# A change to a kernel

A Trainium2 kernel in raw Bass for eight cores. Each change is traced through the code before it is run; then its result is given, and at the end why.

## The inputs

From the reference program:

~~~python
kernel_name = 'mk_seq_preln_d1_jaxref_1024_a85ac7'
def setup_inputs(seed: int = 0):
    np.random.seed(seed)
    _w = jnp.asarray
    def _L0_attn_setup():
        import jax, jax.numpy as jnp
        import numpy as np
        N_HEAD = 16
        key = jax.random.key(seed)
        ks = jax.random.split(key, 5)
        B, T, C = (4, 1024, 1024)
        d = C // N_HEAD
        x = jax.random.normal(ks[0], (B, T, C), dtype=jnp.float32)
        w_attn = jax.random.normal(ks[1], (C, 3 * C), dtype=jnp.float32) * 0.02
        w_proj = jax.random.normal(ks[2], (C, C), dtype=jnp.float32) * 0.02
        embk = 0.02 * jax.random.normal(ks[3], (T, d), dtype=jnp.float32)
        embv = 0.02 * jax.random.normal(ks[4], (T, d), dtype=jnp.float32)
        return {'x': x, 'w_attn': w_attn, 'w_proj': w_proj, 'embk': embk, 'embv': embv}
    _L0_attn_in = _L0_attn_setup()
    def _L0_ffn_setup():
        import jax, jax.numpy as jnp
        import numpy as np
        B, S, D, H, E = (4, 2048, 1024, 2048, 8)
        key = jax.random.key(seed)
        ks = jax.random.split(key, 8)
        scale = 0.02
        return {'x': jax.random.normal(ks[0], (B, S, D), dtype=jnp.float32), 'Wr': jax.random.normal(ks[1], (D, E), dtype=jnp.float32) * scale, 'br': jnp.zeros((E,), dtype=jnp.float32), 'W1': jax.random.normal(ks[2], (E, D, H), dtype=jnp.float32) * scale, 'b1': jnp.zeros((E, H), dtype=jnp.float32), 'W2': jax.random.normal(ks[3], (E, H, D), dtype=jnp.float32) * scale, 'b2': jnp.zeros((E, D), dtype=jnp.float32)}
    _L0_ffn_in = _L0_ffn_setup()
    _d = {
        "L0_attn_x": _L0_attn_in["x"],
        "L0_attn_w_attn": _L0_attn_in["w_attn"],
        "L0_attn_w_proj": _L0_attn_in["w_proj"],
        "L0_attn_embk": _L0_attn_in["embk"],
        "L0_attn_embv": _L0_attn_in["embv"],
        "L0_ffn_Wr": _L0_ffn_in["Wr"],
        "L0_ffn_br": _L0_ffn_in["br"],
        "L0_ffn_W1": _L0_ffn_in["W1"],
        "L0_ffn_b1": _L0_ffn_in["b1"],
        "L0_ffn_W2": _L0_ffn_in["W2"],
        "L0_ffn_b2": _L0_ffn_in["b2"],
    }
    _x0 = _d["L0_attn_x"]
    _d["L0_attn_x"] = jax.random.normal(jax.random.fold_in(jax.random.key(seed), 1), (8, 2048, 1024), dtype=_x0.dtype)
    del _x0
    return _d
~~~

## The kernel

This version passes the check below. Parts that the changes do not touch are left out, as marked.

~~~python
import numpy as np
import ml_dtypes
import concourse.bass as bass
import concourse.mybir as mybir
from concourse.bass_utils import run_bass_kernel_spmd
from concourse.bass import AP
from contextlib import ExitStack
F32 = mybir.dt.float32
U32 = mybir.dt.uint32
I32 = mybir.dt.int32
BF16 = mybir.dt.bfloat16
AF = mybir.ActivationFunctionType
ALU = mybir.AluOpType
AXX = mybir.AxisListType.X
T = 2048
C = 1024
NT = 16
HD = 2048
NE = 8
NEGBIG = -1.0e30
NV = 256
NU = 128
ND = 1024
NK = 1152
WR = 1280
PAD = 384
NSLOT = 8
R_AHEAD = 9
Y_LAG = 8
REL = 2
NB = 15
NA = 8
XW = 1040
OUT = 1 << 20
NCONST = 14 * 16
NCROW = 8 + 7 + 64 + NB
WP = 4
FP = 16
class Ring:
    def __init__(self, size):
        self.at = {}
        self.uses = [0] * size
        self.n = 0
    def take(self, key):
        k = self.n % len(self.uses)
        self.n += 1
        self.at[key] = (k, self.uses[k])
        self.uses[k] += 1
def first_key(i):
    return max(0, (i - 8) * 128)
def chunks(n):
    return [(c, min(c + 512, n)) for c in range(0, n, 512)]
def projection_order():
    order = [("xtr", t, 0) for t in range(4)]
    for g in range(4):
        groups = [("q", g, p) for p in range(8)] + [("k", g, p) for p in range(8)] + [("v", g, s) for s in range(8)]
        for n, group in enumerate(groups):
            order.append(group)
            if g < 3 and n in (3, 8, 13, 18):
                order.append(("xtr", 4 * g + 4 + (n - 3) // 5, 0))
    return order
def distances(i):
    return min(i + 1, 8) * 128
def attention_order():
    order = [("r", v, c) for v in range(R_AHEAD) for c in range(len(chunks(distances(v // 16))))]
# ... lines 66 to 112 left out
def build():
    nc = bass.Bass("TRN2", target_bir_lowering=False)
    x_in = nc.dram_tensor("x", [T, C], F32, kind="ExternalInput").ap()
    w_attn = nc.dram_tensor("w_attn", [C, 3 * C], F32, kind="ExternalInput").ap()
    w_proj = nc.dram_tensor("w_proj", [C, C], F32, kind="ExternalInput").ap()
    ekr_in = nc.dram_tensor("ekr", [64, ND], F32, kind="ExternalInput").ap()
    evr_in = nc.dram_tensor("evr", [ND, 64], F32, kind="ExternalInput").ap()
    wr_in = nc.dram_tensor("wr", [128, 64], F32, kind="ExternalInput").ap()
    br_in = nc.dram_tensor("br", [1, NE], F32, kind="ExternalInput").ap()
    w1_in = nc.dram_tensor("w1", [NE * 128, 8 * HD], F32, kind="ExternalInput").ap()
    b1_in = nc.dram_tensor("b1", [NE * 128, 16], F32, kind="ExternalInput").ap()
    w2_in = nc.dram_tensor("w2", [NE * 128, 16 * C], F32, kind="ExternalInput").ap()
    b2_in = nc.dram_tensor("b2", [NE, C], F32, kind="ExternalInput").ap()
    eye_bf = nc.dram_tensor("eye_bf", [128, 128], BF16, kind="ExternalInput").ap()
    crow_in = nc.dram_tensor("crow", [1, NCROW], F32, kind="ExternalInput").ap()
    pcol_in = nc.dram_tensor("pcol", [128, 2], F32, kind="ExternalInput").ap()
    tokid_in = nc.dram_tensor("tokid", [128, NT], I32, kind="ExternalInput").ap()
    upper_in = nc.dram_tensor("upper", [128, 128], BF16, kind="ExternalInput").ap()
    y_out = nc.dram_tensor("y", [T, C], F32, kind="ExternalOutput").ap()
    xs_w = nc.dram_tensor("xs", [NB * 256, XW // 2], I32, kind="Internal").ap()
    xs = xs_w.bitcast(BF16)
    btab = nc.dram_tensor("btab", [40, C], BF16, kind="Internal").ap()
    x_spill = nc.dram_tensor("x_spill", [T, C], F32, kind="Internal").ap()
    rs = nc.dram_tensor("rs", [NSLOT * 2 * 128, WR], BF16, kind="Internal").ap()
    bm = nc.dram_tensor("bm", [NSLOT * 2 * 128, WR], BF16, kind="Internal").ap()
# ... lines 138 to 146 left out
        elif kind in ("q", "v", "r"):
            rbanks.take((kind, a, b))
        elif kind == "xtr":
            tbanks.take((kind, a))
        elif kind == "t":
            tbanks.take((kind, a))
            grp_no[a] = len(grp_no)
        elif kind in ("yt", "xt"):
            tbanks.take((kind, a))
        elif kind == "proj":
            for dc in range(2):
                banks.take((kind, a, dc))
        elif kind == "lg":
            banks.take((kind, a))
    bank_of = {key: (k, use) for key, (k, use) in banks.at.items()}
    bank_of.update({key: (2 + k, use) for key, (k, use) in rbanks.at.items()})
    with ExitStack() as gctx:
        E = gctx.enter_context
        def sem(name):
            return E(nc.semaphore(name))
        eye_sb = E(nc.sbuf_tensor("eye_sb", [128, 128], BF16))
        upper_sb = E(nc.sbuf_tensor("upper_sb", [128, 128], BF16))
        onesm_sb = E(nc.sbuf_tensor("onesm_sb", [128, 128], BF16))
        crow_sb = E(nc.sbuf_tensor("crow_sb", [128, NCROW], F32))
        pcol_sb = E(nc.sbuf_tensor("pcol_sb", [128, 2], F32))
        tokid_sb = E(nc.sbuf_tensor("tokid_sb", [128, NT], I32))
        br_sb = E(nc.sbuf_tensor("br_sb", [128, NE], F32))
        wr_sb = E(nc.sbuf_tensor("wr_sb", [128, 64], BF16))
        b1a_sb = E(nc.sbuf_tensor("b1a_sb", [128, NE * 16], F32))
        ekr_sb = E(nc.sbuf_tensor("ekr_sb", [128, ND], BF16))
        evf_sb = E(nc.sbuf_tensor("evf_sb", [128, 64], F32))
        st_sb = E(nc.sbuf_tensor("st_sb", [128, 64], F32))
        cst_sb = E(nc.sbuf_tensor("cst_sb", [128, 8], F32))
        mx_sb = E(nc.sbuf_tensor("mx_sb", [128, 2 * 16], F32))
        sum_sb = E(nc.sbuf_tensor("sum_sb", [128, 2 * 16], F32))
        ysc_sb = E(nc.sbuf_tensor("ysc_sb", [128, 2 * 16], F32))
        lg_sb = E(nc.sbuf_tensor("lg_sb", [128, 128], F32))
        xt_sb = E(nc.sbuf_tensor("xt_sb", [128, 2 * C], F32))
        s_const = sem("s_const")
        s_ms = sem("s_ms")
        s_fill = sem("s_fill")
        s_neg = sem("s_neg")
        s_zero = sem("s_zero")
        s_xsz = sem("s_xsz")
        s_x = [sem(f"s_x{k}") for k in range(2)]
        s_st = sem("s_st")
        s_rs = sem("s_rs")
        s_xn = sem("s_xn")
        s_wq = [sem(f"s_wq{k}") for k in range(3)]
        s_full = [sem(f"s_full{k}") for k in range(4)]
        s_free = [sem(f"s_free{k}") for k in range(4)]
        s_tfull = [sem(f"s_tfull{k}") for k in range(2)]
        s_tfree = [sem(f"s_tfree{k}") for k in range(2)]
        s_rw = [sem(f"s_rw{k}") for k in range(4)]
        s_rd = [sem(f"s_rd{k}") for k in range(3)]
        s_tab = sem("s_tab")
        s_exp = sem("s_exp")
        s_pw = [sem(f"s_pw{k}") for k in range(4)]
        s_bt = [sem(f"s_bt{k}") for k in range(3)]
        s_av = sem("s_av")
        s_ysd = sem("s_ysd")
        s_ys = sem("s_ys")
        s_wp = sem("s_wp")
        s_xq = [sem(f"s_xq{k}") for k in range(2)]
        s_spill = [sem(f"s_spill{k}") for k in range(2)]
        s_xn2 = sem("s_xn2")
        s_btab = sem("s_btab")
        s_bst = sem("s_bst")
        s_bld = sem("s_bld")
        s_rt = sem("s_rt")
        s_rexp = sem("s_rexp")
        s_rank = sem("s_rank")
        s_scat = sem("s_scat")
        s_wf = [sem(f"s_wf{k}") for k in range(4)]
        s_w1 = [sem(f"s_w1{k}") for k in range(2)]
        s_w2 = [sem(f"s_w2{k}") for k in range(2)]
        s_b1 = sem("s_b1")
        s_xr = [sem(f"s_xr{k}") for k in range(3)]
        s_xt = sem("s_xt")
        s_xb = sem("s_xb")
        s_meta = sem("s_meta")
        s_xg = [sem(f"s_xg{k}") for k in range(3)]
        s_h = sem("s_h")
        s_relu = sem("s_relu")
        s_o = sem("s_o")
        s_ev = sem("s_ev")
        s_y = [sem(f"s_y{k}") for k in range(3)]
        with ExitStack() as actx:
            A = actx.enter_context
            q_sb = A(nc.sbuf_tensor("q_sb", [128, NT * XW], BF16))
            pt_sb = A(nc.sbuf_tensor("pt_sb", [128, 3 * 1024], BF16))
            neg_sb = A(nc.sbuf_tensor("neg_sb", [128, 128], BF16))
            evr_sb = A(nc.sbuf_tensor("evr_sb", [128, 8 * 64], BF16))
            gap_sb = A(nc.sbuf_tensor("gap_sb", [128, 128], BF16))
            k_sb = A(nc.sbuf_tensor("k_sb", [128, 8 * T], BF16))
            v_sb = A(nc.sbuf_tensor("v_sb", [128, 16 * C], BF16))
            with ExitStack() as p1:
                B = p1.enter_context
                xnT = B(nc.sbuf_tensor("xnT", [128, 2 * 8 * 512], BF16))
                wqkv_sb = B(nc.sbuf_tensor("wqkv_sb", [128, 8 * 3072], BF16))
                xn_sb = B(nc.sbuf_tensor("xn_sb", [128, 2 * C], BF16))
                zero_sb = B(nc.sbuf_tensor("zero_sb", [128, WR // 2], BF16))
                fill_sb = B(nc.sbuf_tensor("fill_sb", [128, XW], BF16))
                btab_sb = B(nc.sbuf_tensor("btab_sb", [40, C], BF16))
                bt32_sb = B(nc.sbuf_tensor("bt32_sb", [40, C], F32))
            rel_sb = A(nc.sbuf_tensor("rel_sb", [128, 6 * (PAD + NK)], BF16))
            prv_sb = A(nc.sbuf_tensor("prv_sb", [128, 4 * ND], BF16))
            s_sb = A(nc.sbuf_tensor("s_sb", [128, 2 * T], F32))
            p_sb = A(nc.sbuf_tensor("p_sb", [128, 2 * 2 * T], BF16))
            bt_sb = A(nc.sbuf_tensor("bt_sb", [128, 6 * ND], BF16))
            wproj_sb = A(nc.sbuf_tensor("wproj_sb", [128, 8 * C], BF16))
            y_sb = A(nc.sbuf_tensor("y_sb", [128, C], BF16))
            yT_sb = A(nc.sbuf_tensor("yT_sb", [128, C], BF16))
            ps_s = [A(nc.psum_tensor(f"ps_s{k}", [128, 512], F32)) for k in range(4)]
            ps_t = [A(nc.psum_tensor(f"ps_t{k}", [128, 1024], BF16)) for k in range(2)]
            ps_y = [A(nc.psum_tensor(f"ps_y{k}", [128, 512], F32)) for k in range(2)]
        with ExitStack() as fctx:
            A = fctx.enter_context
            hT_sb = A(nc.sbuf_tensor("hT_sb", [128, 2 * 4096], BF16))
            xg_sb = A(nc.sbuf_tensor("xg_sb", [128, 3 * 2 * C], F32))
            w_sb = A(nc.sbuf_tensor("w_sb", [128, 2 * 32768], BF16))
            ohx_sb = A(nc.sbuf_tensor("ohx_sb", [40, NB * 128], BF16))
            bias_sb = A(nc.sbuf_tensor("bias_sb", [40, C], BF16))
            b1_sb = A(nc.sbuf_tensor("b1_sb", [128, NB * 16], F32))
            xb_sb = A(nc.sbuf_tensor("xb_sb", [128, 2 * C], BF16))
            xr_sb = A(nc.sbuf_tensor("xr_sb", [128, 3 * 2 * C], BF16))
            meta_sb = A(nc.sbuf_tensor("meta_sb", [128, NB * 4], I32))
            dp_sb = A(nc.sbuf_tensor("dp_sb", [128, 256], F32))
            oh_sb = A(nc.sbuf_tensor("oh_sb", [128, 128], BF16))
            r16_sb = A(nc.sbuf_tensor("r16_sb", [128, 5 * 16], F32))
            r8_sb = A(nc.sbuf_tensor("r8_sb", [128, 4 * 8], F32))
            cmp_sb = A(nc.sbuf_tensor("cmp_sb", [128, 8 * 23], F32))
            eb_sb = A(nc.sbuf_tensor("eb_sb", [128, 3 * NB], F32))
            pos_sb = A(nc.sbuf_tensor("pos_sb", [128, NT], U32))
            widx_sb = A(nc.sbuf_tensor("widx_sb", [128, NB], U32))
        steps = [n // 2 if n % 2 == 0 else NB - 1 - n // 2 for n in range(NB)]
        last_group = max(grp_no, key=grp_no.get)
        N_MS = 10
        N_NEG = NSLOT * 2 * 16
        q_f = q_sb[:].bitcast(F32).tensor
        q_i = q_sb[:].bitcast(I32).tensor
        def xt(i):
            return xt_sb[:, (i % 2) * C:(i % 2 + 1) * C]
        def xn(i):
            return xn_sb[:, (i % 2) * C:(i % 2 + 1) * C]
        ekr32 = v_sb[:, 0:2 * ND].bitcast(F32)
        evr32 = v_sb[:, 2 * ND:2 * ND + 1024].bitcast(F32)
        def xn2(i):
            return q_sb[:, i * XW:i * XW + C]
        def qT(v):
            i, h = divmod(v, 16)
            return q_sb[64 * (h % 2):64 * (h % 2) + 64, i * XW + h // 2 * 128:i * XW + (h // 2 + 1) * 128]
        def kT(v, a, b):
            h = v % 16
            return k_sb[64 * (h % 2):64 * (h % 2) + 64, h // 2 * T + a:h // 2 * T + b]
        def rel(v, a, b):
            o = v % 6 * (PAD + NK) + PAD
            return rel_sb[:, o + a:o + b]
        def prv(v, a, b):
            o = v % 4 * ND
            return prv_sb[:, o + a:o + b]
        def pw(v, a, b):
            o = v % 4 * T
            return p_sb[:, o + a:o + b]
        def group(key):
            v, g = key
            i = v // 16
            if g == REL:
                return bt_sb[:, v % 6 * ND:v % 6 * ND + distances(i)]
            return pw(v, g * 1024, min((g + 1) * 1024, (i + 1) * 128))
        def sums(v):
            o = v // 16 % 2 * 16 + v % 16
            return sum_sb[:, o:o + 1]
        def neg_max(v, n):
            o = v % 4 * 8 + n
            return mx_sb[:, o:o + 1]
        def key_chunks(v):
            return chunks((v // 16 + 1) * 128)
        def count(u, ring, by=16):
            return by * (u // ring + 1)
        def w1(q, k0, k1):
            return w_sb[:, q * 32768 + k0 * HD:q * 32768 + k1 * HD]
        def w2(q, m0, m1):
            return w_sb[:, q * 32768 + 16384 + m0 * C:q * 32768 + 16384 + m1 * C]
        def xb(n):
            return xb_sb[:]
        def xr(n):
            return xr_sb[:, (n % 3) * 2 * C:(n % 3 + 1) * 2 * C]
        def xbank(n, half):
            return ps_s[(10 * n + half) % 4][:].bitcast(BF16)
        def hbank(n, m):
            return ps_s[(10 * n + 2 + m // 2) % 4][:, m % 2 * 256:m % 2 * 256 + 256]
        def uses_done(eng, uses):
            n, rest = divmod(uses, 10)
            if rest <= 2:
                eng.wait_ge(s_xb, 2 * n + rest)
            else:
                eng.wait_ge(s_relu, 16 * n + 2 * (rest - 2))
        def hT(n, m):
            return hT_sb[:, (n % 2) * 4096 + m * 256:(n % 2) * 4096 + (m + 1) * 256]
        def xg(n, half):
            o = (n % 3 * 2 + half) * C
            return xg_sb[:, o:o + C]
        def meta_gate(n, half):
            o = (steps[n] * 2 + half) * 2
            return meta_sb[:, o:o + 1].bitcast(F32)
        def meta_token(n, half):
            o = (steps[n] * 2 + half) * 2
            return meta_sb[:, o + 1:o + 2].bitcast(U32)
        d_sb, pr_sb = dp_sb[:, 0:128], dp_sb[:, 128:256]
        def per_tile(t):
            return t.rearrange("p (i e) -> p i e", e=8)
        def spread_e(t16):
            return AP(t16.tensor, t16.offset, [t16.ap[0], [1, NT], [0, 8]])
        def spread_i(t8):
            return AP(t8.tensor, t8.offset, [t8.ap[0], [0, NT], [1, 8]])
        iota8 = crow_sb[:, 0:8]
        thr7 = crow_sb[:, 8:15]
        low88 = crow_sb[:, 15:79]
        bidx = crow_sb[:, 79:79 + NB]
        mx16, sum16, gate16, v16, pos16 = [r16_sb[:, k * 16:(k + 1) * 16] for k in range(5)]
        nb8, end8, s8, n8 = [r8_sb[:, k * 8:(k + 1) * 8] for k in range(4)]
        eb, same, wf = [eb_sb[:, k * NB:(k + 1) * NB] for k in range(3)]
        ps_rank = ps_y[1]
        ps_o = [ps_t[0][:].bitcast(F32), ps_t[1][:].bitcast(F32), ps_y[0][:], ps_y[1][:]]
        def bank_done(eng, key):
            k, use = bank_of[key]
            eng.wait_ge(s_free[k], use + 1)
        def bank_ready(eng, key):
            k, use = bank_of[key]
            eng.wait_ge(s_full[k], use + 1)
            return k
        def tbank_ready(eng, key):
            k, use = tbanks.at[key]
            eng.wait_ge(s_tfull[k], use + 1)
            return k
        def first_stage_over(eng):
            bank_ready(eng, ("v", 3, 7))
            eng.wait_ge(s_neg, 2 * N_NEG)
            eng.wait_ge(s_zero, N_NEG)
            eng.wait_ge(s_xsz, 16 * 2 * NB)
            eng.wait_ge(s_bst, 16)
        def sync_prog(sp):
            for t in range(NT):
                if t >= 2:
                    sp.wait_ge(s_xn, t - 1)
                sp.dma_start(out=xt(t), in_=x_in[t * 128:(t + 1) * 128, :]).then_inc(s_x[t % 2], 16)
            sp.wait_ge(s_ms, N_MS)
            for n in range(NSLOT * 2):
                sp.dma_start(out=rs[n * 128:(n + 1) * 128, 128 + ND:WR], in_=neg_sb[:]).then_inc(s_neg, 16)
                sp.dma_start(out=rs[n * 128:(n + 1) * 128, 0:128], in_=zero_sb[:, 0:128]).then_inc(s_neg, 16)
            for n in range(NSLOT * 2):
                sp.dma_start(out=bm[n * 128:(n + 1) * 128, 0:128], in_=zero_sb[:, 0:128]).then_inc(s_zero, 16)
            sp.wait_ge(s_fill, 2)
            for b in range(2 * NB):
                sp.dma_start(out=xs_w[b * 128:(b + 1) * 128, :], in_=fill_sb[:].bitcast(I32)).then_inc(s_xsz, 16)
            for kind, u, b in stage2:
                i = u // 8 if kind in ("rw", "rd", "pw", "bt") else u
                if kind in ("rw", "rd", "pw", "bt"):
                    lo, n = first_key(i), (i + 1) * 128
                    nn, nd = n - lo, distances(i)
                    slot = (u % NSLOT) * 2 * 128 * WR
                    dram_skew = [[WR - 1, 128], [128 * WR, 2], [1, nn]]
                if kind == "rw":
                    for v in (2 * u, 2 * u + 1):
                        for c in range(len(chunks(nd))):
                            bank_done(sp, ("r", v, c))
                    if u >= NSLOT:
                        sp.wait_ge(s_rd[(u - NSLOT) % 3], count(u - NSLOT, 3))
                    sp.dma_start(out=AP(rs.tensor, slot + 128 + ND - nd, [[WR, 128], [128 * WR, 2], [1, nd]]),
                                 in_=AP(prv_sb[:].tensor, (u % 2) * 2 * ND, [[4 * ND, 128], [ND, 2], [1, nd]])
                                 ).then_inc(s_rw[u % 4], 16)
                elif kind == "rd":
                    sp.wait_ge(s_rw[u % 4], count(u, 4))
                    if u == 0:
                        sp.wait_ge(s_neg, 2 * N_NEG)
                    if u >= 3:
                        for v in (2 * u - 6, 2 * u - 5):
                            bank_done(sp, ("qk", v, len(key_chunks(v)) - 1))
                    sp.dma_start(out=AP(rel_sb[:].tensor, (u % 3) * 2 * (PAD + NK) + PAD,
                                        [[6 * (PAD + NK), 128], [PAD + NK, 2], [1, nn]]),
                                 in_=AP(rs.tensor, slot + WR - 1 - nn, dram_skew)).then_inc(s_rd[u % 3], 16)
                elif kind == "pw":
                    sp.wait_ge(s_exp, 2 * u + 2)
                    if u == 0:
                        sp.wait_ge(s_zero, N_NEG)
                    if u >= NSLOT:
                        sp.wait_ge(s_bt[(u - NSLOT) % 3], count(u - NSLOT, 3))
                    sp.dma_start(out=AP(bm.tensor, slot + 128, [[WR, 128], [128 * WR, 2], [1, nn]]),
                                 in_=AP(p_sb[:].tensor, (u % 2) * 2 * T + lo, [[4 * T, 128], [T, 2], [1, nn]])
                                 ).then_inc(s_pw[u % 4], 16)
                elif kind == "bt":
                    sp.wait_ge(s_pw[u % 4], count(u, 4))
                    if u >= 3:
                        tbank_ready(sp, ("t", (2 * u - 5, REL)))
                    sp.dma_start(out=AP(bt_sb[:].tensor, (u % 3) * 2 * ND, [[6 * ND, 128], [ND, 2], [1, nd]]),
                                 in_=AP(bm.tensor, slot + 1 + nn - nd, [[WR + 1, 128], [128 * WR, 2], [1, nd]])
                                 ).then_inc(s_bt[u % 3], 16)
                elif kind == "xl":
                    if i >= 2:
# ... lines 447 to 468 left out
        def scalar_prog(act):
            act.wait_ge(s_ms, N_MS)
            def norm_scale(n):
                o = (n % 2) * 32
                act.wait_ge(s_st, 3 * (n + 1))
                act.activation(st_sb[:, o + 16:o + 17], st_sb[:, o + 14:o + 15], AF.Ln, bias=cst_sb[:, 0:1]).then_inc(s_rs, 1)
                act.wait_ge(s_rs, 2 * n + 1)
                act.activation(st_sb[:, o + 15:o + 16], st_sb[:, o + 16:o + 17], AF.Exp, bias=cst_sb[:, 2:3],
                               scale=cst_sb[:, 1:2]).then_inc(s_rs, 1)
# ... lines 478 to 534 left out
            def copy_rows(n):
                for half in range(2):
                    act.wait_ge(s_xt, 2 * n + half + 1)
                    if n >= 1:
                        act.wait_ge(s_h, 16 * n)
                    act.copy(xb(n).rearrange("p (k t) -> p k t", k=8)[:, :, half * 128:(half + 1) * 128],
                             xbank(n, half).rearrange("p (k t) -> p k t", k=8)).then_inc(s_xb, 1)
            act.wait_ge(s_b1, 2 * NE - 1)
            copy_rows(0)
            for n in range(NB):
# ... lines 545 to 551 left out
                if n + 1 < NB:
                    copy_rows(n + 1)
        def copy_group(eng, copy, key):
            n = grp_no[key]
            w = group(key).shape[1]
            k = tbank_ready(eng, ("t", key))
            if n >= 3:
                eng.wait_ge(s_av, n - 2)
            copy(pt_sb[:, (n % 3) * 1024:(n % 3) * 1024 + w], ps_t[k][:, 0:w]).then_inc(s_tfree[k], 1)
        def vector_prog(dve):
# ... lines 562 to 574 left out
            def norm_stats(n, src):
                o = (n % 2) * 32
                dve.bn_stats(st_sb[:, o:o + 6], src[:, 0:512]).then_inc(s_st, 1)
                dve.bn_stats(st_sb[:, o + 6:o + 12], src[:, 512:1024]).then_inc(s_st, 1)
                dve.wait_ge(s_st, 3 * n + 2)
                dve.bn_aggr(st_sb[:, o + 13:o + 15], st_sb[:, o:o + 12]).then_inc(s_st, 1)
            def norm_tile(t):
                o = (t % 2) * 32
                dve.wait_ge(s_x[t % 2], 16 * (t // 2 + 1))
                norm_stats(t, xt(t))
                dve.wait_ge(s_rs, 2 * t + 2)
                if t >= 2:
                    tbank_ready(dve, ("xtr", t - 2))
                dve.tensor_scalar(xn(t), xt(t), st_sb[:, o + 13:o + 14], st_sb[:, o + 15:o + 16],
                                  ALU.subtract, ALU.mult).then_inc(s_xn, 1)
# ... lines 590 to 609 left out
            for kind, u, b in stage2:
                if kind == "qk":
# ... lines 612 to 628 left out
                    dve.tensor_tensor_reduce(s_sb[:, u % 2 * T + a:u % 2 * T + e], ps_s[k][:, 0:e - a], bias, -1.0,
                                             3.0e38 if b == 0 else neg_max(u, b - 1), ALU.add, ALU.min,
                                             neg_max(u, b)).then_inc(s_free[k], 1)
                elif kind == "t" and grp_no[u] % 3 != 2:
# ... lines 633 to 666 left out
            dve.wait_ge(s_rt, 1)
            dve.tensor_reduce(mx16, per_tile(lg_sb[:]), axis=AXX, op=ALU.max).then_inc(s_rt, 1)
            dve.wait_ge(s_rt, 2)
            dve.tensor_tensor(per_tile(d_sb), per_tile(lg_sb[:]), spread_e(mx16), ALU.subtract).then_inc(s_rt, 1)
            dve.wait_ge(s_rt, 3)
            dve.scalar_tensor_tensor(per_tile(lg_sb[:]), per_tile(d_sb), 0.0, spread_i(iota8), ALU.is_ge, ALU.mult).then_inc(s_rt, 1)
            dve.wait_ge(s_rt, 4)
            dve.tensor_reduce(v16, per_tile(lg_sb[:]), axis=AXX, op=ALU.min).then_inc(s_rt, 1)
            dve.wait_ge(s_rt, 5)
            dve.tensor_tensor(per_tile(oh_sb[:]), spread_i(iota8), spread_e(v16), ALU.is_equal).then_inc(s_rt, 1)
# ... lines 677 to 748 left out
        def tensor_prog(pe):
            def bank_free(key):
                k, use = bank_of[key]
                if use > 0:
                    pe.wait_ge(s_free[k], use)
                return k
            def tbank_free(key):
                k, use = tbanks.at[key]
                if use > 0:
                    pe.wait_ge(s_tfree[k], use)
                return k
            def transposes(key, src, n):
                k = tbank_free(key)
                for cb in range(n):
                    ins = pe.transpose(ps_t[k][:, cb * 128:(cb + 1) * 128], src[:, cb * 128:(cb + 1) * 128], eye_sb[:])
                ins.then_inc(s_tfull[k], 1)
# ... lines 765 to 799 left out
                              start=True, stop=True).then_inc(s_full[k], 1)
                elif kind == "qk":
                    a, e = key_chunks(u)[b]
                    k = bank_free(("qk", u, b))
                    pe.matmul(ps_s[k][:, 0:e - a], qT(u), kT(u, a, e), start=True, stop=True).then_inc(s_full[k], 1)
                elif kind == "t":
                    v, g = u
                    if g == REL:
                        pe.wait_ge(s_bt[v // 2 % 3], count(v // 2, 3))
                    else:
                        pe.wait_ge(s_exp, v + 1)
                    transposes(("t", u), group(u), group(u).shape[1] // 128)
                elif kind == "av":
                    v, g = u
                    i, h = divmod(v, 16)
                    tk, use = tbanks.at[("t", u)]
                    pe.wait_ge(s_tfree[tk], use + 1)
                    opens = h % 8 == 0 and g == 0
                    if opens and i >= 1:
                        pe.wait_ge(s_ys, 2 * (i - 1) + h // 8 + 1)
                    o = (grp_no[u] % 3) * 1024
                    nt = group(u).shape[1] // 128
                    for j in range(nt):
                        if g == REL:
                            val = evr_sb[:, (8 - nt + j) * 64:(9 - nt + j) * 64]
                        else:
                            val = v_sb[:, (8 * g + j) * C + h * 64:(8 * g + j) * C + (h + 1) * 64]
                        ins = pe.matmul(ps_y[h // 8][:, (h % 8) * 64:(h % 8 + 1) * 64], pt_sb[:, o + j * 128:o + (j + 1) * 128],
                                        val, start=(opens and j == 0), stop=(g == REL and h % 8 == 7 and j == nt - 1),
                                        skip_group_check=True)
                    ins.then_inc(s_av, 1)
                elif kind == "yt":
                    pe.wait_ge(s_ys, 2 * u + 2)
                    transposes(("yt", u), y_sb[:], 8)
                elif kind == "proj":
                    tk, use = tbanks.at[("yt", u)]
                    pe.wait_ge(s_tfree[tk], use + 1)
                    if u == 0:
                        pe.wait_ge(s_wp, 128)
                    for dc in range(2):
                        k = bank_free(("proj", u, dc))
                        for kk in range(8):
                            ins = pe.matmul(ps_s[k][:], yT_sb[:, kk * 128:(kk + 1) * 128],
                                            wproj_sb[:, kk * C + dc * 512:kk * C + (dc + 1) * 512],
                                            start=(kk == 0), stop=(kk == 7))
                        ins.then_inc(s_full[k], 1)
                elif kind == "xt":
                    pe.wait_ge(s_xn2, u + 1)
                    transposes(("xt", u), xn2(u), 8)
                elif kind == "lg":
                    tk, use = tbanks.at[("xt", u)]
                    pe.wait_ge(s_tfree[tk], use + 1)
                    k = bank_free(("lg", u))
                    for kk in range(8):
                        ins = pe.matmul(ps_s[k][:, 0:8], yT_sb[:, kk * 128:(kk + 1) * 128], wr_sb[:, kk * 8:(kk + 1) * 8],
                                        start=(kk == 0), stop=(kk == 7))
                    ins.then_inc(s_full[k], 1)
            pe.wait_ge(s_rt, 6)
            pe.matmul(ps_rank[:, 0:128], upper_sb[:], oh_sb[:], start=True, stop=False, skip_group_check=True)
            for d in range(1, 17):
                ins = pe.matmul(ps_rank[:, d * 8:136], onesm_sb[:], oh_sb[:, 0:(17 - d) * 8],
                                start=False, stop=(d == 16), skip_group_check=True)
            ins.then_inc(s_rank, 1)
            def first_loaded(j):
                for k in range(4):
                    pe.wait_ge(s_wf[k], FP * 4 * (j + 1))
            def onehot(n):
                b = steps[n]
                return ohx_sb[:, b * 128:(b + 1) * 128]
            def second(n):
                q = n % 2
                if n < 2:
                    first_loaded(2 * n + 1)
                else:
                    pe.wait_ge(s_w2[q], 16 * WP * (n // 2))
                pe.wait_ge(s_relu, 16 * n + 16)
                for half in range(2):
                    for dc in range(2):
                        if n >= 1:
                            pe.wait_ge(s_ev, 4 * (n - 1) + 2 * half + dc + 1)
                        for m in range(16):
                            pe.matmul(ps_o[2 * half + dc], hT(n, m)[:, half * 128:(half + 1) * 128],
                                      w2(q, m, m + 1)[:, dc * 512:(dc + 1) * 512], start=(m == 0), stop=False)
                        pe.matmul(ps_o[2 * half + dc], onehot(n), bias_sb[:, dc * 512:(dc + 1) * 512],
                                  start=False, stop=True).then_inc(s_o, 1)
            pe.wait_ge(s_rt, 30)
            pe.wait_ge(s_bld, 16)
            for k in range(2):
                pe.wait_ge(s_free[k], banks.uses[k])
                pe.wait_ge(s_free[2 + k], rbanks.uses[k])
            def rows(n):
                pe.wait_ge(s_xr[n % 3], 16 * (n // 3 + 1))
                for half in range(2):
                    if 10 * n + half >= 4:
                        uses_done(pe, 10 * n + half - 3)
                    for cb in range(8):
                        ins = pe.transpose(xbank(n, half)[:, cb * 128:(cb + 1) * 128],
                                           xr(n)[:, half * C + cb * 128:half * C + (cb + 1) * 128], eye_sb[:])
                    ins.then_inc(s_xt, 1)
            rows(0)
            for n in range(NB):
                q = n % 2
                if n in (1, 2):
                    second(n - 1)
                if n < 2:
                    first_loaded(2 * n)
                else:
                    pe.wait_ge(s_w1[q], 16 * WP * (n // 2))
                pe.wait_ge(s_xb, 2 * n + 2)
                for m in range(16):
                    if m % 2 == 0 and 10 * n + m // 2 >= 2:
                        uses_done(pe, 10 * n + 2 + m // 2 - 3)
                    for kk in range(8):
                        ins = pe.matmul(hbank(n, m),
                                        w1(q, kk, kk + 1)[:, m * 128:(m + 1) * 128],
                                        xb(n)[:, kk * 256:(kk + 1) * 256], start=(kk == 0), stop=(kk == 7))
                    ins.then_inc(s_h, 1)
                if n + 1 < NB:
                    rows(n + 1)
                if n >= 3:
                    second(n - 1)
            second(NB - 1)
        def gpsimd_prog(gp):
            gp.dma_start(out=eye_sb[:], in_=eye_bf).then_inc(s_const, 16)
            gp.dma_start(out=ekr32[0:64, :], in_=ekr_in).then_inc(s_const, 16)
            gp.dma_start(out=ekr32[64:128, :], in_=ekr_in).then_inc(s_const, 16)
            for j in range(3):
                for k in range(8):
                    gp.dma_start(out=wqkv_sb[:, k * 3072 + j * C:k * 3072 + (j + 1) * C],
                                 in_=w_attn[k * 128:(k + 1) * 128, j * C:(j + 1) * C]).then_inc(s_wq[j], 16)
                if j == 0:
                    gp.dma_start(out=evr32.rearrange("p (n d) -> p n d", d=64),
                                 in_=evr_in.rearrange("(n p) d -> p n d", p=128)).then_inc(s_const, 16)
                    gp.dma_start(out=evf_sb[:], in_=AP(evr_in.tensor, 0, [[0, 128], [1, 64]])).then_inc(s_const, 16)
                    gp.dma_start(out=upper_sb[:], in_=upper_in).then_inc(s_const, 16)
                    gp.dma_start(out=crow_sb[:], in_=AP(crow_in.tensor, 0, [[0, 128], [1, NCROW]])).then_inc(s_const, 16)
                    gp.dma_start(out=pcol_sb[:], in_=pcol_in).then_inc(s_const, 16)
                    gp.dma_start(out=tokid_sb[:], in_=tokid_in).then_inc(s_const, 16)
                    gp.dma_start(out=br_sb[:], in_=AP(br_in.tensor, 0, [[0, 128], [1, NE]])).then_inc(s_const, 16)
                    gp.dma_start(out=wr_sb[:], in_=wr_in).then_inc(s_const, 16)
                    gp.dma_start(out=b1a_sb[:].rearrange("p (e m) -> p e m", m=16),
                                 in_=b1_in.rearrange("(e p) m -> p e m", p=128)).then_inc(s_const, 16)
                    for r in (0, 32):
                        gp.dma_start(out=bt32_sb[r:r + 8, :], in_=b2_in).then_inc(s_const, 16)
            gp.memset(btab_sb[:], 0.0).then_inc(s_btab, 1)
            gp.wait_ge(s_btab, 1)
            gp.wait_ge(s_const, NCONST)
            gp.tensor_copy(btab_sb[0:8, :], bt32_sb[0:8, :]).then_inc(s_btab, 1)
            gp.tensor_copy(btab_sb[32:40, :], bt32_sb[32:40, :]).then_inc(s_btab, 1)
            gp.wait_ge(s_btab, 3)
            gp.tensor_tensor(bt32_sb[32:40, :], bt32_sb[32:40, :], btab_sb[32:40, :], ALU.subtract).then_inc(s_btab, 1)
            gp.wait_ge(s_btab, 4)
            gp.tensor_copy(btab_sb[32:40, :], bt32_sb[32:40, :]).then_inc(s_btab, 1)
            gp.wait_ge(s_btab, 5)
            gp.dma_start(out=btab, in_=btab_sb[:]).then_inc(s_bst, 16)
            first_stage_over(gp)
            for k in range(8):
                gp.dma_start(out=wproj_sb[:, k * C:(k + 1) * C], in_=w_proj[k * 128:(k + 1) * 128, :]).then_inc(s_wp, 16)
            def first_weights(j, e, k0=0, k1=FP):
                w_in, cols = (w1_in, w1(j // 2, 0, 8)) if j % 2 == 0 else (w2_in, w2(j // 2, 0, 16))
                for k in range(k0, k1):
                    if j > 0 or k >= 4:
                        gp.wait_ge(s_wf[k % 4], FP * 4 * j + 16 * (k // 4))
                    w = 16384 // FP
                    gp.dma_start(out=cols[:, k * w:(k + 1) * w], in_=w_in[e * 128:(e + 1) * 128, k * w:(k + 1) * w]
                                 ).then_inc(s_wf[k % 4], 16)
            bank_ready(gp, ("qk", NV - 1, len(key_chunks(NV - 1)) - 1))
            first_weights(0, 0)
            gp.wait_ge(s_av, grp_no[NV - 1, 1] + 1)
            first_weights(1, 0)
            reg_sorted = gp.to_reg(NB * 256 - 1)
            reg_expert = gp.to_reg(NE * 128 - 1)
            reg_token = gp.to_reg(T - 1)
            gp.wait_ge(s_xsz, 16 * 2 * NB)
            gp.wait_ge(s_rt, 22)
            for i in range(NT):
                if i % 2 == 1:
                    first_weights(2, NE - 1, i // 2, i // 2 + 1)
                gp.indirect_dma_start(xs_w, bass.IndirectOffsetOnAxis(pos_sb[:, i:i + 1], 0),
                                      q_sb[:, i * XW:(i + 1) * XW].bitcast(I32), None,
                                      bounds_check=reg_sorted, oob_is_err=False).then_inc(s_scat, 16)
            def weights1(n):
                b = steps[n]
                for k in range(WP):
                    gp.indirect_dma_start(w1(n % 2, 8 // WP * k, 8 // WP * (k + 1)), None, w1_in,
                                          bass.IndirectOffsetOnAxis(widx_sb[:, b:b + 1], 0), element_offset=16384 // WP * k,
                                          bounds_check=reg_expert, oob_is_err=False).then_inc(s_w1[n % 2], 16)
            def weights2(n):
                b = steps[n]
                for k in range(WP):
                    gp.indirect_dma_start(w2(n % 2, 16 // WP * k, 16 // WP * (k + 1)), None, w2_in,
                                          bass.IndirectOffsetOnAxis(widx_sb[:, b:b + 1], 0), element_offset=16384 // WP * k,
                                          bounds_check=reg_expert, oob_is_err=False).then_inc(s_w2[n % 2], 16)
            def rows_out(n):
                for half in range(2):
                    gp.wait_ge(s_ev, 4 * n + 2 * half + 2)
                    gp.indirect_dma_start(y_out, bass.IndirectOffsetOnAxis(meta_token(n, half), 0), xg(n, half), None,
                                          bounds_check=reg_token, oob_is_err=False).then_inc(s_y[n % 3], 16)
            def residual(n):
                if n >= 3:
                    gp.wait_ge(s_y[n % 3], 32 * (n // 3))
                for half in range(2):
                    gp.indirect_dma_start(xg(n, half), None, x_spill, bass.IndirectOffsetOnAxis(meta_token(n, half), 0),
                                          bounds_check=reg_token, oob_is_err=False).then_inc(s_xg[n % 3], 16)
            first_weights(2, NE - 1, NT // 2)
            gp.wait_ge(s_scat, 16 * NT)
            for k in range(2):
                gp.wait_ge(s_spill[k], 16 * NT // 2)
            gp.wait_ge(s_meta, 16)
            residual(0)
            first_weights(3, NE - 1)
            residual(1)
            gp.wait_ge(s_rt, 29)
            for n in range(NB):
                if n >= 2:
                    residual(n)
                if n + 2 < NB:
                    gp.wait_ge(s_h, 16 * (n + 1))
                    weights1(n + 2)
                if n >= 1:
                    if n + 1 < NB:
                        gp.wait_ge(s_o, 4 * n)
                        weights2(n + 1)
                    rows_out(n - 1)
            rows_out(NB - 1)
        with nc.Block() as block:
            block.sync(sync_prog)
            block.scalar(scalar_prog)
            block.vector(vector_prog)
            block.tensor(tensor_prog)
            block.gpsimd(gpsimd_prog)
    mybir.codegen_inst_isa_subclasses(nc)
    return nc
def _host_consts():
    bf = ml_dtypes.bfloat16
    eye = np.eye(128, dtype=np.float32).astype(bf)
    crow = np.concatenate([np.arange(8) - 8, 256 * np.arange(1, 8), np.tril(np.ones((8, 8))).reshape(-1),
                           np.arange(NB)]).astype(np.float32)[None]
    pcol = np.stack([np.arange(128), np.full(128, -1)], axis=1).astype(np.float32)
    pcol[0:8, 1] = np.arange(8)
    pcol[32:40, 1] = np.arange(8)
    tokid = (np.arange(NT)[None] * 128 + np.arange(128)[:, None]).astype(np.int32)
    upper = np.triu(np.ones((128, 128), dtype=np.float32), 1).astype(bf)
    return dict(eye_bf=eye, crow=crow, pcol=pcol, tokid=tokid, upper=upper)
def by_partition(w, n):
    w = np.asarray(w, dtype=np.float32)
    return np.ascontiguousarray(w.reshape(w.shape[0], n, 128, w.shape[2]).transpose(0, 2, 1, 3).reshape(w.shape[0] * 128, -1))
_BUILD_CACHE = {}
def _get_nc():
    if "nc" not in _BUILD_CACHE:
        _BUILD_CACHE["nc"] = build()
    return _BUILD_CACHE["nc"]
def kernel(L0_attn_x, L0_attn_w_attn, L0_attn_w_proj, L0_attn_embk, L0_attn_embv,
           L0_ffn_Wr, L0_ffn_br, L0_ffn_W1, L0_ffn_b1, L0_ffn_W2, L0_ffn_b2):
    x = np.ascontiguousarray(np.asarray(L0_attn_x, dtype=np.float32))
    w_attn = np.ascontiguousarray(np.asarray(L0_attn_w_attn, dtype=np.float32))
    w_proj = np.ascontiguousarray(np.asarray(L0_attn_w_proj, dtype=np.float32))
    embk = np.asarray(L0_attn_embk, dtype=np.float32)
    embv = np.asarray(L0_attn_embv, dtype=np.float32)
    wr = by_partition(np.asarray(L0_ffn_Wr)[None], C // 128)
    br = np.ascontiguousarray(np.asarray(L0_ffn_br, dtype=np.float32).reshape(1, NE))
    w1 = by_partition(L0_ffn_W1, C // 128)
    b1 = by_partition(np.asarray(L0_ffn_b1)[:, :, None], HD // 128)
    w2 = by_partition(L0_ffn_W2, HD // 128)
    b2 = np.ascontiguousarray(np.asarray(L0_ffn_b2, dtype=np.float32))
    far_first = ND - 1 - np.arange(ND)
    ekr = np.ascontiguousarray(embk[far_first].T)
# ... lines 1067 to 1075 left out
~~~

## The check

Each version is built for the chip and then run in the instruction-level simulator with its race detector on. The run must end, and the outputs must be finite and agree with the reference within bounds. A version can fail by a data race, a semaphore race, a deadlock, NaN or inf, wrong values, a read of memory that it has not written, or a refusal by the build. The simulator fills memory that was never written with NaN and refuses most reads of bytes that still belong to an earlier tile. The race detector takes semaphore waits and drains, with what follows from them, as order. Queue order serves between TensorE's matmuls and transposes, except in the row-tile case below; on another engine it does not order a compute instruction's write after an earlier compute instruction's read, whatever the distance. It also counts as data races, when nothing orders them, two engines on one PSUM bank and 32-partition quadrant, reads included; two matmuls from different row tiles of one tiling mode into one bank and quadrant; and two Pool instructions in which different Q7 cores both read or both write the same 16 partitions, the cores being counted from each operand's start partition. A wait on an engine's compute instruction covers its earlier compute instructions. Most reads of SBUF or PSUM bytes last written under another tensor's name are refused, padding included.

## Change 1, to the kernel above

~~~diff
--- before.py
+++ after.py
@@ -218,8 +218,6 @@
         s_rank = sem("s_rank")
         s_scat = sem("s_scat")
         s_wf = [sem(f"s_wf{k}") for k in range(4)]
-        s_w1 = [sem(f"s_w1{k}") for k in range(2)]
-        s_w2 = [sem(f"s_w2{k}") for k in range(2)]
         s_b1 = sem("s_b1")
         s_xr = [sem(f"s_xr{k}") for k in range(3)]
         s_xt = sem("s_xt")
@@ -369,6 +367,12 @@
         eb, same, wf = [eb_sb[:, k * NB:(k + 1) * NB] for k in range(3)]
         ps_rank = ps_y[1]
         ps_o = [ps_t[0][:].bitcast(F32), ps_t[1][:].bitcast(F32), ps_y[0][:], ps_y[1][:]]
+        def piece_loaded(eng, j, k):
+            eng.wait_ge(s_wf[k], FP * 4 * 4 + 16 * (j + 1))
+        def layer1(n):
+            return max(0, 2 * n - 5)
+        def layer2(n):
+            return min(2 * n - 2, 2 * NB - 5)
         def bank_done(eng, key):
             k, use = bank_of[key]
             eng.wait_ge(s_free[k], use + 1)
@@ -871,7 +875,8 @@
                 if n < 2:
                     first_loaded(2 * n + 1)
                 else:
-                    pe.wait_ge(s_w2[q], 16 * WP * (n // 2))
+                    for k in range(WP):
+                        piece_loaded(pe, layer2(n), k)
                 pe.wait_ge(s_relu, 16 * n + 16)
                 for half in range(2):
                     for dc in range(2):
@@ -904,7 +909,8 @@
                 if n < 2:
                     first_loaded(2 * n)
                 else:
-                    pe.wait_ge(s_w1[q], 16 * WP * (n // 2))
+                    for k in range(WP):
+                        piece_loaded(pe, layer1(n), k)
                 pe.wait_ge(s_xb, 2 * n + 2)
                 for m in range(16):
                     if m % 2 == 0 and 10 * n + m // 2 >= 2:
@@ -978,18 +984,27 @@
                 gp.indirect_dma_start(xs_w, bass.IndirectOffsetOnAxis(pos_sb[:, i:i + 1], 0),
                                       q_sb[:, i * XW:(i + 1) * XW].bitcast(I32), None,
                                       bounds_check=reg_sorted, oob_is_err=False).then_inc(s_scat, 16)
+            def few_under_way(j, k):
+                if j == 0:
+                    piece_loaded(gp, -1, k)
+                if k >= 2:
+                    piece_loaded(gp, j, k - 2)
+                elif j >= 1:
+                    piece_loaded(gp, j - 1, k + 2)
             def weights1(n):
                 b = steps[n]
                 for k in range(WP):
+                    few_under_way(layer1(n), k)
                     gp.indirect_dma_start(w1(n % 2, 8 // WP * k, 8 // WP * (k + 1)), None, w1_in,
                                           bass.IndirectOffsetOnAxis(widx_sb[:, b:b + 1], 0), element_offset=16384 // WP * k,
-                                          bounds_check=reg_expert, oob_is_err=False).then_inc(s_w1[n % 2], 16)
+                                          bounds_check=reg_expert, oob_is_err=False).then_inc(s_wf[k], 16)
             def weights2(n):
                 b = steps[n]
                 for k in range(WP):
+                    few_under_way(layer2(n), k)
                     gp.indirect_dma_start(w2(n % 2, 16 // WP * k, 16 // WP * (k + 1)), None, w2_in,
                                           bass.IndirectOffsetOnAxis(widx_sb[:, b:b + 1], 0), element_offset=16384 // WP * k,
-                                          bounds_check=reg_expert, oob_is_err=False).then_inc(s_w2[n % 2], 16)
+                                          bounds_check=reg_expert, oob_is_err=False).then_inc(s_wf[k], 16)
             def rows_out(n):
                 for half in range(2):
                     gp.wait_ge(s_ev, 4 * n + 2 * half + 2)
~~~

### Trace

1. The diff by hunk.
   - Hunk 1 deletes the semaphore lists `s_w1` and `s_w2`.
   - Hunk 2 adds `piece_loaded(eng, j, k)`, a wait on `s_wf[k]` at 256 + 16(j+1), and the index maps `layer1(n)` and `layer2(n)`.
   - Hunk 3, in `second(n)`, replaces one wait on `s_w2[q]` by four waits on `s_wf[0..3]`.
   - Hunk 4 does the same for the first layer, in place of `s_w1[q]`.
   - Hunk 5 adds `few_under_way` on the Pool queue before each indirect piece, and moves the increments of `weights1` and `weights2` to `s_wf[k]`. No buffer, bank or shape changes.

2. Deleted names. Printed uses were the two PE waits and the two Pool increments, and all four are replaced. Parts of `sync_prog`, `scalar_prog` and `vector_prog` are left out; they are described as untouched, and no printed line there names these semaphores.

3. Base value of `s_wf[k]`. `first_weights(j, e)` runs k = 0..15 with `then_inc(s_wf[k % 4], 16)`, so each j gives each semaphore 4 × 16 = 64. The calls are j = 0, j = 1, j = 2 and j = 3. For j = 2, the loop `if i % 2 == 1` issues pieces 0..7 (i = 1, 3, ..., 15), then `first_weights(2, NE - 1, NT // 2)` issues 8..15. That makes 16 pieces, hence 64 again. After four calls each semaphore reaches 256 = `FP * 4 * 4`. `piece_loaded(gp, -1, k)` waits for exactly 256.

4. Is the load number j really the Pool issue order? The loop runs by hand:
   - n = 0: `weights1(2)`.
   - n = 1: `weights1(3)`, `weights2(2)`.
   - n = 2: `weights1(4)`, `weights2(3)`.
   - n = 7: `weights1(9)`, `weights2(8)`.
   - n = 12: `weights1(14)`, `weights2(13)`.
   - n = 13: 13 + 2 < 15 is false, so only `weights2(14)`.
   - n = 14: neither.

   The sequence numbers are w1(2)=0, w1(3)=1, w2(2)=2, w1(4)=3, w2(3)=4, and so on. `layer1`: max(0, −1)=0, 1, 3; n = 9 gives 13; n = 14 gives 23. `layer2`: 2, 4; n = 8 gives 14; n = 13 gives 24; n = 14 gives min(26, 25) = 25. At n = 7, the loads before it number 1 + 2×6 = 13, so w1(9)=13 and w2(8)=14. The end is 23, 24, 25, for 26 loads in all. The maps agree at both irregular ends.

5. Can two DMAs be in flight on one `s_wf[k]`, so that a partial count is met by the wrong increments? The Trainium skill, on DMA semaphores, says that engines' increments arrive separately and that two transfers sharing one semaphore can satisfy a wait early, so this needs exact tracing.
   - j = 0: before k = 0, 1 the Pool queue waits `s_wf[0]`, `s_wf[1]` ≥ 256. Before k = 2 it waits `s_wf[2]` ≥ 256 and `s_wf[0]` ≥ 272. Before k = 3, `s_wf[3]` ≥ 256 and `s_wf[1]` ≥ 272.
   - j = 1: before k = 0 the wait is `piece_loaded(gp, 0, 2)`, that is `s_wf[2]` ≥ 272. Piece (1,0) increments `s_wf[0]`, whose previous piece (0,0) was already waited for at (0,2). Before k = 1, `s_wf[3]` ≥ 272. Before k = 2, `s_wf[0]` ≥ 288; its own semaphore's predecessor (0,2) was waited for at (1,0). Before k = 3, `s_wf[1]` ≥ 288.
   - j = 13: (13,0) follows the wait for (12,0) made at (12,2); (13,1) follows (12,1), made at (12,3); (13,2) follows (12,2), made at (13,0); (13,3) follows (12,3), made at (13,1).
   - j = 25: the same chain, ending with `s_wf[k]` at 256 + 416 = 672.

   Every semaphore therefore has at most one DMA outstanding, and a value of 256 + 16(j+1) can be made only by pieces 0..j complete.

6. The same question over the earlier loads: `gp.wait_ge(s_wf[k % 4], FP * 4 * j + 16 * (k // 4))` precedes each `first_weights` piece after the first four. The hand-over to j = 0 is closed by the 256 wait, so the chain is unbroken. PE's `first_loaded(j)` waits 64, 128, 192, 256 stay prefixes of that chain; a later increment arriving early cannot make them false.

7. PE waits against what it reads. First layer at n = 2: `piece_loaded(pe, 0, k)` for k = 0..3 means 272 on all four, covering the four pieces of `w1(0, 2k, 2k+2)`. At n = 3: 288, slot 1. `second(2)`: j = 2, 304, covering the four pieces of `w2(0, 4k, 4k+4)`. At n = 9: 256 + 16×14 = 480. At n = 14: `layer1` gives 640; `second(13)` 656; `second(14)` 672. `range(WP)` is 4, equal to the length of `s_wf` and to the number of pieces, so no piece is missed.

8. Could a Pool write now land while PE still reads the slot? The callers' gates are kept: `gp.wait_ge(s_h, 16 * (n + 1))` before `weights1(n + 2)` and `gp.wait_ge(s_o, 4 * n)` before `weights2(n + 1)`. For w1(2) into slot 0, s_h ≥ 16 means all first-layer groups of n = 0 are done. For w2(2), s_o ≥ 4 means `second(0)` is done. For w2(14) at loop n = 13, s_o ≥ 52 means `second(12)` is done, the last reader of that slot. Overwriting the preloaded pieces is also ordered, since PE had waited for them before those reads.

9. Do the new waits close a cycle? Each `few_under_way` wait names a piece issued earlier on the same queue: (j, k−2), (j−1, k+2), or the preload. Those DMAs need nothing later from Pool. PE's wait for w1(n) also demands all earlier numbers, the latest being w2(n−2), which Pool issues before w1(n) anyway. Trip n = 3: Pool needs s_h ≥ 64 for w1(5); PE's layer 3 needs load 1, issued in trip 1. Then s_o ≥ 12 needs `second(2)`, load 2, issued in trip 1. PE reaches it after layer 3 and `rows(4)`, neither needing anything from trip 3. At the tail, w2(14) needs s_o ≥ 52, that is `second(12)`, which needs load 22, issued in trip 11. No cycle.

10. Could delayed `rows_out` and `residual` calls starve DVE or PE? They follow loads on the Pool queue that finish by themselves, and the queue's call order is the same as before. The delay costs time only.

11. Python and operand checks. `piece_loaded`, `layer1` and `layer2` are defined in `build` before the programs are called. `few_under_way` is defined before `weights1`. The loop variable `k` in `second` and in the PE loop shadows nothing used later (`kk`, `m` are separate). Indirect operands and their sizes are unchanged. The largest count of `s_wf[k]` is 672, and the passing kernel already counts `s_av` to 128×2 + 128×3 = 640.

12. Forecast. The riskiest new access is PE's read of an indirectly loaded slot under a semaphore shared by both layers and the preload. It is closed by step 5: `few_under_way` leaves one DMA per `s_wf[k]`, and step 4 shows the numbering exact, including `min(2 * n - 2, 2 * NB - 5)`. No fault was met, so the version is expected to pass.

Verdict before the run: it passes the check (chance of passing: 95 in 100).

### Result

The version passed the check. It also gave the right result on a Trainium2 chip.

## Why change 1 passed

A near version failed with a semaphore race:

~~~text
SemaphoreRace: PE (I-24042) waits for semaphore $158 s_wf0 >= 256, which can be met by Pool (I-27370) (incremented it to 208), Pool (I-27378) (incremented it to 224), Pool (I-27386) (incremented it to 240), Pool (I-27394) (incremented it to 256) and also by Pool (I-27370) (incremented it to 208), Pool (I-27378) (incremented it to 224), Pool (I-27386) (incremented it to 240), Pool (I-27405) (incremented it to 272): on hardware the wait may pass after either.
~~~

From that version to this one:

~~~diff
--- before.py
+++ after.py
@@ -373,5 +373,5 @@
             return max(0, 2 * n - 5)
         def layer2(n):
-            return 2 * n - 2
+            return min(2 * n - 2, 2 * NB - 5)
         def bank_done(eng, key):
             k, use = bank_of[key]
@@ -986,4 +986,6 @@
                                       bounds_check=reg_sorted, oob_is_err=False).then_inc(s_scat, 16)
             def few_under_way(j, k):
+                if j == 0:
+                    piece_loaded(gp, -1, k)
                 if k >= 2:
                     piece_loaded(gp, j, k - 2)
~~~

The place most open to failure is the hand-over from the preload to the indirect loads, because both now count on `s_wf[k]`. The last `first_weights(3, NE - 1)` pieces take each semaphore to 256, which PE awaits in `first_loaded(3)`.

In the near version, `few_under_way` for j = 0 and k < 2 waited for nothing. The first indirect piece could therefore be issued while the last preload piece on `s_wf0` was still outstanding. The message shows this: PE's wait for 256 can be met by the Pool DMA counted to 256, or, with that one missing, by the later Pool DMA counted to 272 (piece (0, 0) of `weights1(2)`, the first increment of `s_wf0` after the preload).

`if j == 0:` with `piece_loaded(gp, -1, k)` makes Pool wait for 256 on `s_wf[k]` before that piece. The rule comes from the message and from the Trainium skill on DMA semaphores: two transfers in flight on one semaphore can fill each other's count. After j = 0, the waits on `k - 2` and `k + 2` leave one DMA outstanding per semaphore.

The near version also lacked the `min` in `layer2`. There `layer2(14)` is 26, while the last load is number 25, so before issuing that load Pool would wait in `few_under_way(26, 0)` for 672 on `s_wf[2]`, which load 24 leaves at 656, and PE would wait for 688; neither count would be reached. The printed message does not show that fault, and its effect was not run.

The trace in hindsight. The forecast was right. Step 5 decided it: it traces the 256 wait before each j = 0 piece, which is what the near version lacked, and step 6 names that hand-over. Step 4 recounts the 26 loads and finds `min(2 * n - 2, 2 * NB - 5)` exact at 25.

Step 11's count of `s_av`, "to 128×2 + 128×3 = 640", holds. Tiles 0 to 7 have at most 1024 keys, so two groups per head with `REL`; tiles 8 to 15 have three. With 16 heads each that is 128×2 + 128×3 = 640.

Step 2 leaned on left-out lines for the absence of the removed names; the pass settles that, and the doubts about a cycle in steps 9 and 10.

To carry over. When DMA streams that had their own semaphores are merged onto one, check that each DMA that a wait on that semaphore does not count is ordered after that wait or after the DMAs that it counts, the first DMA after the hand-over included, and that the load numbers stay exact at the last trips.
